# Attention stage: the per-token sum of squares for the group norm moves from a ones-matmul to PE transposes and an accumulating ScalarE copy

A Trainium2 kernel in raw Bass, reviewed for correctness before it was run.

## The reference

~~~python
import numpy as np
import jax
import jax.numpy as jnp
def _softmax(x, axis=-1):
    return jax.nn.softmax(x, axis=axis)
def _gelu(x):
    return jax.nn.gelu(x, approximate=True)
def _silu(x):
    return jax.nn.silu(x)
def _sigmoid(x):
    return jax.nn.sigmoid(x)
def _layernorm(x, axis=-1, eps=1e-05):
    m = jnp.mean(x, axis=axis, keepdims=True)
    v = jnp.var(x, axis=axis, keepdims=True)
    return (x - m) / jnp.sqrt(v + eps)
def _scatter_add(tgt, idx, src, axis=0):
    return tgt.at[idx].add(src)
def _segment_sum(src, seg, n):
    return jax.ops.segment_sum(src, seg, n)
kernel_name = 'mk_adaln_attn_ffn_d1_seqx_r8_b8c92d'
def setup_inputs(seed: int=0):
    np.random.seed(seed)
    _w = jnp.asarray
    def _rec_inputs():
        import jax
        import jax.numpy as jnp
        _rk = jax.random.key(seed)
        x = -0.000125 + 0.9999 * jax.random.normal(jax.random.fold_in(_rk, 1), (128, 32, 512), jnp.float32)
        _lenS = 32 - jax.random.randint(jax.random.fold_in(_rk, 7), (128,), 0, max(1, 32 // 4) + 1, jnp.int32)
        _lenS2 = 32 - jax.random.randint(jax.random.fold_in(_rk, 8), (128,), 0, max(1, 32 // 4) + 1, jnp.int32)
        cond_128 = 0.0061147 + 1.02565 * jax.random.normal(jax.random.fold_in(_rk, 11), (128, 128), jnp.float32)
        fside_S_0 = -0.022604 + 0.987366 * jax.random.normal(jax.random.fold_in(_rk, 12), (32,), jnp.float32)
        return (x, cond_128, fside_S_0)
    x, cond_128, fside_S_0 = _rec_inputs()
    def _L0_cond_setup():
        import jax, jax.numpy as jnp
        import numpy as np
        K = 8
        T = 1.0
        D_EMBD = 128
        IN_C = 32
        OUT_C = 32
        BS = 32
        H = 512
        HID = 128
        key = jax.random.key(seed)
        ks = jax.random.split(key, 10)
        s = lambda fan_in: 1.0 / np.sqrt(fan_in)
        return {'x': jax.random.normal(ks[0], (BS, IN_C, H), dtype=jnp.float32), 'embedding': jax.random.normal(ks[1], (BS, D_EMBD), dtype=jnp.float32), 'W0': jax.random.normal(ks[2], (D_EMBD, HID), dtype=jnp.float32) * s(D_EMBD), 'b0': jnp.zeros((HID,), dtype=jnp.float32), 'W1': jax.random.normal(ks[3], (HID, HID), dtype=jnp.float32) * s(HID), 'b1': jnp.zeros((HID,), dtype=jnp.float32), 'W2': jax.random.normal(ks[4], (HID, K), dtype=jnp.float32) * s(HID), 'b2': jnp.zeros((K,), dtype=jnp.float32), 'weight': jax.random.normal(ks[5], (K, OUT_C, IN_C, 1), dtype=jnp.float32) * s(IN_C), 'bias_k': jax.random.normal(ks[6], (K, OUT_C), dtype=jnp.float32) * 0.1}
    _L0_cond_all = _L0_cond_setup()
    _L0_cond_in = {k: v for k, v in _L0_cond_all.items() if k in ('W0', 'b0', 'W1', 'b1', 'W2', 'b2', 'weight', 'bias_k')}
    del _L0_cond_all
    def _L0_attn_setup():
        import jax, jax.numpy as jnp
        import numpy as np
        from jax import lax
        H = 64
        P = 64
        N = 128
        G = 8
        K = 4
        D_MODEL = 512
        I = H * P
        GN = G * N
        CONV_DIM = I + 2 * GN
        PROJ = I + CONV_DIM + H
        EPS = 1e-05
        GROUP_SIZE = I // G
        def _reference_tuple_inner(hidden_states, in_proj_w, conv_weight, conv_bias, dt_bias, A_log, D, norm_weight, out_proj_w):
            B, L, _ = hidden_states.shape
            proj = jnp.einsum('bld,pd->blp', hidden_states, in_proj_w)
            gate = proj[..., :I]
            hbc = proj[..., I:I + CONV_DIM]
            dt = proj[..., -H:]
            pad = jnp.pad(hbc, ((0, 0), (K - 1, 0), (0, 0)))
            conv = conv_bias
            for k in range(K):
                conv = conv + pad[:, k:k + L, :] * conv_weight[:, k]
            xBC = jax.nn.silu(conv)
            x = xBC[..., :I].reshape(B, L, H, P)
            Bm = xBC[..., I:I + GN].reshape(B, L, G, N)
            Cm = xBC[..., I + GN:].reshape(B, L, G, N)
            hpg = H // G
            B_h = jnp.repeat(Bm, hpg, axis=2)
            C_h = jnp.repeat(Cm, hpg, axis=2)
            dt_p = jax.nn.softplus(dt + dt_bias)
            A = -jnp.exp(A_log)
            dA = jnp.exp(dt_p * A)
            dtx = dt_p[..., None] * x
            def step(state, inp):
                dA_t, dtx_t, B_t, C_t = inp
                state = state * dA_t[..., None, None] + dtx_t[..., None] * B_t[:, :, None, :]
                y_t = jnp.einsum('bhpn,bhn->bhp', state, C_t)
                return (state, y_t)
            xs = (jnp.moveaxis(dA, 1, 0), jnp.moveaxis(dtx, 1, 0), jnp.moveaxis(B_h, 1, 0), jnp.moveaxis(C_h, 1, 0))
            state0 = jnp.zeros((B, H, P, N), jnp.float32)
            final_state, ys = lax.scan(step, state0, xs)
            y = jnp.moveaxis(ys, 0, 1) + x * D[None, None, :, None]
            y = y.reshape(B, L, I)
            yg = y.reshape(B, L, G, GROUP_SIZE)
            var = jnp.mean(yg * yg, axis=-1, keepdims=True)
            yn = (yg * lax.rsqrt(var + EPS)).reshape(B, L, I) * norm_weight
            yn = yn * jax.nn.silu(gate)
            out = jnp.einsum('bli,di->bld', yn, out_proj_w)
            conv_state_new = jnp.moveaxis(hbc[:, L - (K - 1):, :], 1, 2)
            return (out, conv_state_new, final_state)
        key = jax.random.key(seed)
        ks = jax.random.split(key, 6)
        B, L = (2, 256)
        s = 0.02
        return {'hidden_states': jax.random.normal(ks[0], (B, L, D_MODEL), jnp.float32), 'in_proj_w': jax.random.normal(ks[1], (PROJ, D_MODEL), jnp.float32) * s, 'conv_weight': jax.random.normal(ks[2], (CONV_DIM, K), jnp.float32) * s, 'conv_bias': jnp.zeros((CONV_DIM,), jnp.float32), 'dt_bias': jnp.ones((H,), jnp.float32), 'A_log': jnp.log(jnp.arange(1, H + 1, dtype=jnp.float32)), 'D': jnp.ones((H,), jnp.float32), 'norm_weight': jnp.ones((I,), jnp.float32), 'out_proj_w': jax.random.normal(ks[3], (D_MODEL, I), jnp.float32) * s}
    _L0_attn_all = _L0_attn_setup()
    _L0_attn_in = {k: v for k, v in _L0_attn_all.items() if k in ('in_proj_w', 'conv_weight', 'conv_bias', 'dt_bias', 'A_log', 'D', 'norm_weight', 'out_proj_w')}
    del _L0_attn_all
    def _L0_cond2_setup():
        import jax, jax.numpy as jnp
        import numpy as np
        from jax import lax
        N, C_IN, L = (32, 32, 512)
        C_OUT, K, GROUPS = (32, 9, 4)
        C_DIM, PAD, STRIDE = (128, 4, 1)
        key = jax.random.key(seed)
        k1, k2, k3, k4, k5 = jax.random.split(key, 5)
        x = jax.random.normal(k1, (N, C_IN, L), dtype=jnp.float32)
        c = jax.random.normal(k2, (N, C_DIM), dtype=jnp.float32)
        weight = jax.random.normal(k3, (C_OUT, C_IN // GROUPS, K), dtype=jnp.float32)
        c_weight = jax.random.normal(k4, (C_OUT, C_DIM), dtype=jnp.float32)
        bias = jax.random.normal(k5, (C_OUT,), dtype=jnp.float32)
        return {'x': x, 'c': c, 'weight': weight, 'c_weight': c_weight, 'bias': bias}
    _L0_cond2_all = _L0_cond2_setup()
    _L0_cond2_in = {k: v for k, v in _L0_cond2_all.items() if k in ('weight', 'c_weight')}
    del _L0_cond2_all
    def _L0_ffn_setup():
        import jax, jax.numpy as jnp
        import numpy as np
        B_L, B_H = (4, 8)
        LIN_SLOPE, LIN_INTER, EST_T = (1.0, 0.0, 64.0)
        BATCH, SEQ, IN_F, OUT_F = (4, 256, 512, 512)
        MAX_BITS = 8
        def dequant_kbit(qweight, lut, bit):
            O, I32 = (qweight.shape[1], qweight.shape[2])
            shifts = jnp.arange(32, dtype=jnp.int32)
            idx = jnp.zeros((O, I32 * 32), dtype=jnp.int32)
            for p in range(bit):
                bits = (qweight[p][:, :, None] >> shifts & 1).reshape(O, I32 * 32)
                idx = idx | bits << p
            return jnp.take_along_axis(lut, idx, axis=1)
        key = jax.random.key(seed)
        k = jax.random.split(key, 5)
        x = jax.random.normal(k[0], (BATCH, SEQ, IN_F), dtype=jnp.float32)
        qweight = jax.random.randint(k[1], (MAX_BITS, OUT_F, IN_F // 32), 0, 2147483647, dtype=jnp.int32)
        lut4 = jax.random.normal(k[2], (OUT_F, 2 ** B_L), dtype=jnp.float32) * 0.02
        lut8 = jax.random.normal(k[3], (OUT_F, 2 ** B_H), dtype=jnp.float32) * 0.02
        bias = jax.random.normal(k[4], (OUT_F,), dtype=jnp.float32) * 0.01
        return {'x': x, 'qweight': qweight, 'lut4': lut4, 'lut8': lut8, 'bias': bias}
    _L0_ffn_all = _L0_ffn_setup()
    _L0_ffn_in = {k: v for k, v in _L0_ffn_all.items() if k in ('qweight', 'lut4', 'lut8', 'bias')}
    del _L0_ffn_all
    return {'x': x, 'cond_128': cond_128, 'fside_S_0': fside_S_0, 'L0_cond_W0': _L0_cond_in['W0'], 'L0_cond_b0': _L0_cond_in['b0'], 'L0_cond_W1': _L0_cond_in['W1'], 'L0_cond_b1': _L0_cond_in['b1'], 'L0_cond_W2': _L0_cond_in['W2'], 'L0_cond_b2': _L0_cond_in['b2'], 'L0_cond_weight': _L0_cond_in['weight'], 'L0_cond_bias_k': _L0_cond_in['bias_k'], 'L0_attn_in_proj_w': _L0_attn_in['in_proj_w'], 'L0_attn_conv_weight': _L0_attn_in['conv_weight'], 'L0_attn_conv_bias': _L0_attn_in['conv_bias'], 'L0_attn_dt_bias': _L0_attn_in['dt_bias'], 'L0_attn_A_log': _L0_attn_in['A_log'], 'L0_attn_D': _L0_attn_in['D'], 'L0_attn_norm_weight': _L0_attn_in['norm_weight'], 'L0_attn_out_proj_w': _L0_attn_in['out_proj_w'], 'L0_cond2_weight': _L0_cond2_in['weight'], 'L0_cond2_c_weight': _L0_cond2_in['c_weight'], 'L0_ffn_qweight': _L0_ffn_in['qweight'], 'L0_ffn_lut4': _L0_ffn_in['lut4'], 'L0_ffn_lut8': _L0_ffn_in['lut8'], 'L0_ffn_bias': _L0_ffn_in['bias']}
def reference(x, cond_128, fside_S_0, L0_cond_W0, L0_cond_b0, L0_cond_W1, L0_cond_b1, L0_cond_W2, L0_cond_b2, L0_cond_weight, L0_cond_bias_k, L0_attn_in_proj_w, L0_attn_conv_weight, L0_attn_conv_bias, L0_attn_dt_bias, L0_attn_A_log, L0_attn_D, L0_attn_norm_weight, L0_attn_out_proj_w, L0_cond2_weight, L0_cond2_c_weight, L0_ffn_qweight, L0_ffn_lut4, L0_ffn_lut8, L0_ffn_bias):
    import jax
    import jax.numpy as jnp
    def _L0_cond_ref(x, embedding, W0, b0, W1, b1, W2, b2, weight, bias_k):
        import jax, jax.numpy as jnp
        import numpy as np
        K = 8
        T = 1.0
        D_EMBD = 128
        IN_C = 32
        OUT_C = 32
        BS = 32
        H = 512
        HID = 128
        h = jax.nn.gelu(embedding @ W0 + b0, approximate=False)
        h = jax.nn.gelu(h @ W1 + b1, approximate=False)
        att = jax.nn.softmax((h @ W2 + b2) / T, axis=-1)
        agg_w = jnp.einsum('bk,koi->boi', att, weight[..., 0])
        agg_b = att @ bias_k
        out = jnp.einsum('boi,bih->boh', agg_w, x) + agg_b[:, :, None]
        return out
    def _L0_attn_ref(hidden_states, in_proj_w, conv_weight, conv_bias, dt_bias, A_log, D, norm_weight, out_proj_w):
        import jax, jax.numpy as jnp
        import numpy as np
        from jax import lax
        H = 64
        P = 64
        N = 128
        G = 8
        K = 4
        D_MODEL = 512
        I = H * P
        GN = G * N
        CONV_DIM = I + 2 * GN
        PROJ = I + CONV_DIM + H
        EPS = 1e-05
        GROUP_SIZE = I // G
        def _reference_tuple_inner(hidden_states, in_proj_w, conv_weight, conv_bias, dt_bias, A_log, D, norm_weight, out_proj_w):
            B, L, _ = hidden_states.shape
            proj = jnp.einsum('bld,pd->blp', hidden_states, in_proj_w)
            gate = proj[..., :I]
            hbc = proj[..., I:I + CONV_DIM]
            dt = proj[..., -H:]
            pad = jnp.pad(hbc, ((0, 0), (K - 1, 0), (0, 0)))
            conv = conv_bias
            for k in range(K):
                conv = conv + pad[:, k:k + L, :] * conv_weight[:, k]
            xBC = jax.nn.silu(conv)
            x = xBC[..., :I].reshape(B, L, H, P)
            Bm = xBC[..., I:I + GN].reshape(B, L, G, N)
            Cm = xBC[..., I + GN:].reshape(B, L, G, N)
            hpg = H // G
            B_h = jnp.repeat(Bm, hpg, axis=2)
            C_h = jnp.repeat(Cm, hpg, axis=2)
            dt_p = jax.nn.softplus(dt + dt_bias)
            A = -jnp.exp(A_log)
            dA = jnp.exp(dt_p * A)
            dtx = dt_p[..., None] * x
            def step(state, inp):
                dA_t, dtx_t, B_t, C_t = inp
                state = state * dA_t[..., None, None] + dtx_t[..., None] * B_t[:, :, None, :]
                y_t = jnp.einsum('bhpn,bhn->bhp', state, C_t)
                return (state, y_t)
            xs = (jnp.moveaxis(dA, 1, 0), jnp.moveaxis(dtx, 1, 0), jnp.moveaxis(B_h, 1, 0), jnp.moveaxis(C_h, 1, 0))
            state0 = jnp.zeros((B, H, P, N), jnp.float32)
            final_state, ys = lax.scan(step, state0, xs)
            y = jnp.moveaxis(ys, 0, 1) + x * D[None, None, :, None]
            y = y.reshape(B, L, I)
            yg = y.reshape(B, L, G, GROUP_SIZE)
            var = jnp.mean(yg * yg, axis=-1, keepdims=True)
            yn = (yg * lax.rsqrt(var + EPS)).reshape(B, L, I) * norm_weight
            yn = yn * jax.nn.silu(gate)
            out = jnp.einsum('bli,di->bld', yn, out_proj_w)
            conv_state_new = jnp.moveaxis(hbc[:, L - (K - 1):, :], 1, 2)
            return (out, conv_state_new, final_state)
        return _reference_tuple_inner(hidden_states, in_proj_w, conv_weight, conv_bias, dt_bias, A_log, D, norm_weight, out_proj_w)[0]
    def _L0_cond2_ref(x, c, weight, c_weight, bias):
        import jax, jax.numpy as jnp
        import numpy as np
        from jax import lax
        N, C_IN, L = (32, 32, 512)
        C_OUT, K, GROUPS = (32, 9, 4)
        C_DIM, PAD, STRIDE = (128, 4, 1)
        out = lax.conv_general_dilated(x, weight, window_strides=(STRIDE,), padding=[(PAD, PAD)], dimension_numbers=('NCH', 'OIH', 'NCH'), feature_group_count=GROUPS)
        ctx = jnp.einsum('nd,od->no', c, c_weight)
        out = out + ctx[:, :, None] + bias[None, :, None]
        return out
    def _L0_ffn_ref(x, qweight, lut4, lut8, bias):
        import jax, jax.numpy as jnp
        import numpy as np
        B_L, B_H = (4, 8)
        LIN_SLOPE, LIN_INTER, EST_T = (1.0, 0.0, 64.0)
        BATCH, SEQ, IN_F, OUT_F = (4, 256, 512, 512)
        MAX_BITS = 8
        def dequant_kbit(qweight, lut, bit):
            O, I32 = (qweight.shape[1], qweight.shape[2])
            shifts = jnp.arange(32, dtype=jnp.int32)
            idx = jnp.zeros((O, I32 * 32), dtype=jnp.int32)
            for p in range(bit):
                bits = (qweight[p][:, :, None] >> shifts & 1).reshape(O, I32 * 32)
                idx = idx | bits << p
            return jnp.take_along_axis(lut, idx, axis=1)
        e = jnp.linalg.norm(x, axis=-1) * LIN_SLOPE + LIN_INTER
        mask = e > EST_T
        w_l = dequant_kbit(qweight, lut4, B_L)
        w_h = dequant_kbit(qweight, lut8, B_H)
        y_l = jnp.einsum('bsi,oi->bso', x, w_l)
        y_h = jnp.einsum('bsi,oi->bso', x, w_h)
        y = jnp.where(mask[..., None], y_h, y_l) + bias
        return y
    x = x + _L0_attn_ref(_L0_cond_ref(x, cond_128, L0_cond_W0, L0_cond_b0, L0_cond_W1, L0_cond_b1, L0_cond_W2, L0_cond_b2, L0_cond_weight, L0_cond_bias_k), L0_attn_in_proj_w, L0_attn_conv_weight, L0_attn_conv_bias, L0_attn_dt_bias, L0_attn_A_log, L0_attn_D, L0_attn_norm_weight, L0_attn_out_proj_w)
    x = x + _L0_ffn_ref(_L0_cond2_ref(x, cond_128, L0_cond2_weight, L0_cond2_c_weight, fside_S_0), L0_ffn_qweight, L0_ffn_lut4, L0_ffn_lut8, L0_ffn_bias)
    return x
_drawn_inputs = setup_inputs
def setup_inputs(seed=0):
    import zlib
    import numpy as np
    out = dict(_drawn_inputs(seed))
    spreads = {'L0_cond_b0': (0.0, 0.8),
     'L0_cond_b1': (0.0, 0.8),
     'L0_cond_b2': (0.0, 2.0),
     'L0_attn_conv_bias': (0.0, 0.1),
     'L0_attn_dt_bias': (1.0, 0.6),
     'L0_attn_D': (1.0, 0.6),
     'L0_attn_norm_weight': (1.0, 0.6)}
    factors = {'L0_cond_W0': 4.013,
     'L0_cond_W1': 3.731,
     'L0_cond_W2': 3.563,
     'L0_cond_bias_k': 8.0,
     'L0_attn_conv_weight': 8.0,
     'L0_attn_A_log': 64.0,
     'L0_ffn_bias': 63.846}
    for name, (base, spread) in spreads.items():
        noise = np.random.default_rng([zlib.crc32(name.encode()), seed]).standard_normal(out[name].shape)
        drawn = base * np.exp(spread * noise) if base else spread * noise
        out[name] = jnp.asarray(drawn.astype(out[name].dtype))
    for name, factor in factors.items():
        out[name] = (out[name] * factor).astype(out[name].dtype)
    return out
~~~

## The kernel before

This version passed the check below.

Parts that the change does not touch are left out, as marked.

~~~python
from contextlib import ExitStack
import concourse.bass as bass
from concourse import mybir
F32 = mybir.dt.float32
F32R = mybir.dt.float32r
I32 = mybir.dt.int32
U8 = mybir.dt.uint8
ALU = mybir.AluOpType
ACT = mybir.ActivationFunctionType
AX = mybir.AxisListType
ds = bass.ds
P = 128
NB, L, DM = 128, 32, 512
TOK = NB * L
BLK = 512
NBLK = TOK // BLK
TT = BLK // P
BT = P // L
KC = DM // P
H, HP, NS, G = 64, 64, 128, 8
INNER = H * HP
GN = G * NS
CONV = INNER + 2 * GN
HG = H // G
GI = INNER // G
CT = GI // P
TAPS = 4
EPS = 1e-5
NEXP = 8
NCODE = 256
OT = DM // P
NIT = G * NBLK
NW4, NW8 = 15, 17
NLOW = 16
KW = 9
R = 4
NQ = (KW - 1 + R - 1) // R + 1
MW = P + NQ - 1
CG = 8
NSQ = 2
NCBQ = KW * R
MASK_T2 = 64.0 * 64.0 * (1.0 + 2.0 ** -23)
DECAY_FLOOR = -200.0
LOGA_CAP = 85.0
PASSES = ((0, 0), (0, 1), (1, 0))
NCV = 2 + CT
NPJ_ALL = NCV + CT
NWC = NCV + CT + KC
SEGB = TT * HG * L // 512
NSTAGE = 4
PREP = 8
NLD, NLD2 = 10, 4
TOP = 163808
LINE = 512
NEARLY = 9
RAW_AT = TOP - 4 * (TOK + 2 * TT * DM)
WT_BYTES = 4 * NPJ_ALL * 2 * DM
HT_BYTES = 4 * 2 * KC * BLK
# ... lines 59 to 61 left out
CTX_AT = X2_AT + 4 * TT * DM
BIAS_AT = CTX_AT + 4 * TOK
PROJ_BANK = (0, 1, 2, 0, 1, 2, 0, 1, 2, 0)
# ... lines 65 to 94 left out
def mix_part(nc, a, sh, ctx):
    def sem(name):
        return ctx.enter_context(nc.semaphore(name))
# ... lines 98 to 147 left out
    TURN = (3, 6, 7, 4, 6, 7, 4, 5, 4, 5, 6, 4, 3, 7)
    TURN_AFTER = (0, 0, 0, 0, 2, 3, 4, 0, 7, 8, 0, 0, 0, 0)
# ... lines 150 to 265 left out
    def gpsimd_part(pool):
        pool.memset(sh.ident[:, :], 0.0).then_inc(s_const, 1)
        pool.wait_ge(s_const, 1)
        pool.affine_select(out=sh.ident[:, :], in_=sh.ident[:, :], compare_op=ALU.not_equal, fill=1.0,
# ... lines 270 to 279 left out
        pool.iota(sh.code_no[:, :], pattern=[[1, NLOW]], base=0, channel_multiplier=0,
                  allow_small_or_imprecise_dtypes=True).then_inc(s_const, 1)
        pool.memset(sh.mask_cb[:, :], 1.0).then_inc(s_const, 1)
        pool.memset(sh.mask_gt[:, :], 1.0).then_inc(s_const, 1)
# ... lines 284 to 294 left out
        pool.memset(sh.neg_half[:, :], -0.5).then_inc(s_const, 1)
        pool.memset(sh.ones[:, :], 1.0).then_inc(s_const, 1)
        pool.memset(byte_ones[:, :], 1).then_inc(s_const, 1)
    def tensor_part(pe):
# ... lines 299 to 314 left out
        pe.transpose(p_mlp[:, 0:NB], cond[:, :], sh.ident[:, :])
        pe.transpose(p_mlp[:, NB:NB + L], cw[:, :], sh.ident[0:L, 0:L]).then_inc(s_pe, 1)
        warm(1)
        pe.wait_ge(s_dve, 2)
        pe.wait_ge(s_net[0], 32)
        pe.matmul(p_mlp[:, 256:256 + NB], w0[:, :], cond_t[:, :], start=True, stop=True).then_inc(s_pe, 1)
        pe.matmul(p_h[0][:, 0:L], cond_t[:, :], cw_t[:, :], start=True, stop=True).then_inc(s_pe, 1)
        warm(2)
        pe.wait_ge(s_act, 1)
        pe.wait_ge(s_net[1], 32)
        pe.matmul(p_mlp[:, 384:384 + NB], w1[:, :], h1[:, :], start=True, stop=True).then_inc(s_pe, 1)
        turn(0)
        pe.wait_ge(s_act, 2)
        pe.wait_ge(s_net[2], 32)
        pe.matmul(p_mlp[:, 192:192 + NEXP], h2[:, :], w2[:, :], start=True, stop=True).then_inc(s_pe, 1)
        turn(1)
        warm(1)
        pe.wait_ge(s_dve, 6)
        pe.transpose(p_agg[0][0:NEXP, 0:NB], att[:, :], sh.ident[:, :]).then_inc(s_pe, 1)
        turn(2)
        pe.wait_ge(s_dve, 7)
        pe.wait_ge(s_exp, 32)
        pe.matmul(p_mlp[:, 208:208 + L], att_t[:, :], bias_k[:, :], start=True, stop=True).then_inc(s_pe, 1)
        for u in range(2):
            ins = pe.matmul(p_agg[u][:, :], att_p[:, :], experts[:, u * 512:(u + 1) * 512],
# ... lines 340 to 446 left out
    def scalar_part(act):
# ... lines 448 to 454 left out
        def weight_high(n):
            act.wait_ge(s_wps, n + 1)
            dst, src = high_of(n)
            act.activation(dst, src, ACT.Copy).then_inc(s_whi, 1)
        act.wait_ge(s_pe, 4)
        act.activation(h2[:, :], p_mlp[:, 384:384 + NB], ACT.Gelu, bias=b1[:, :]).then_inc(s_act, 1)
# ... lines 461 to 477 left out
        act.wait_ge(s_const, 14)
        act.activation(sh.mask_gtr[:, :], sh.mask_gt[:, :], ACT.Copy).then_inc(s_neg, 1)
        def evict_dt(j):
            u = j % 2
# ... lines 482 to 496 left out
        def high(j, k):
            if k == 0:
                act.wait_ge(s_hst[j % 2], 16 * (j // 2) + 16)
            act.wait_ge(s_hp, KC * j + k + 1)
            act.activation(ht[j % 2][:, 0, k, :], p_h[k][:, :], ACT.Copy).then_inc(s_hi, 1)
        def low_plane(b):
            act.activation(sh.low_bits[:, b, :, :].rearrange("p t (w k s) -> p t w k s", s=8, k=4), by_position(bits[:, b, :, :]),
                           ACT.Copy).then_inc(s_plane, 1)
        for jj in range(NBLK // 2):
            j = 2 * jj
# ... lines 507 to 519 left out
            else:
                act.wait_ge(s_pe, 9)
                act.activation(wdt_t[:, 0, :, :].rearrange("p k h -> p (k h)"), p_wdt[:, 0:KC * H], ACT.Copy).then_inc(s_act, 1)
                weight_high(4)
                weight_high(5)
# ... lines 525 to 542 left out
            if jj == 2:
                act.wait_ge(s_bits, 4)
                act.activation(sh.hi[:, :, :].rearrange("p t (w k s) -> p t w k s", s=8, k=4), by_position(bits[:, 4, :, :]),
                               ACT.Copy).then_inc(s_plane, 1)
                act.wait_ge(s_plane, 5)
            if jj == 0:
# ... lines 549 to 560 left out
    def vector_part(dve):
        bit_words = bits[:, :, :, :].rearrange("p n t i -> p (n t i)").bitcast(I32)
        WORDS = OT * DM // 4
# ... lines 564 to 589 left out
        dve.wait_ge(s_pe, 5)
        dve.tensor_tensor(logit[:, :], p_mlp[:, 192:192 + NEXP], b2[:, :], ALU.add).then_inc(s_dve, 1)
        dve.wait_ge(s_dve, 3)
        dve.tensor_reduce(nmax[:, :], logit[:, :], axis=AX.X, op=ALU.max, negate=True).then_inc(s_dve, 1)
        dve.wait_ge(s_act, 3)
        dve.reciprocal(erec[:, :], esum[:, :]).then_inc(s_dve, 1)
        dve.wait_ge(s_dve, 5)
        dve.tensor_scalar(att[:, :], att[:, :], erec[:, :], None, ALU.mult).then_inc(s_dve, 1)
        dve.wait_ge(s_pe, 6)
        dve.tensor_copy(att_t[:, :], p_agg[0][0:NEXP, 0:NB])
# ... lines 600 to 604 left out
        dve.wait_ge(s_side, 16)
        dve.tensor_tensor(ctxb[:, :], p_h[0][:, 0:L], side[:, :], ALU.add).then_inc(s_dve, 1)
        def weight_low(n):
            dve.wait_ge(s_whi, n + 1)
# ... lines 609 to 657 left out
        def decode(jj):
# ... lines 659 to 706 left out
            if jj == 2:
                dve.wait_ge(s_neg, 3)
                dve.tensor_scalar(sh.neg_a[:, :], sh.neg_a[:, :], -1.0, None, ALU.mult).then_inc(s_neg, 1)
            join(2, lb, lc, 13)
            if jj < OT - 1:
# ... lines 712 to 718 left out
        softplus(NBLK // 2 - 1)
        weight_low(12)
        weight_low(13)
        dve.wait_ge(s_hst[0], 16 * (NBLK // 2) + 16)
        dve.wait_ge(s_neg, 4)
        dve.wait_ge(s_dt, NBLK // 2)
    return sync_part, gpsimd_part, tensor_part, scalar_part, vector_part
def attend_part(nc, a, sh, ctx):
    def sem(name):
        return ctx.enter_context(nc.semaphore(name))
    place = Places(nc, next_place(nc), RAW_AT)
    sb = place.take
    sh.stage_at = place.at
    stage = [sb(f"stage{n}", [P, DM]) for n in range(NSTAGE)]
    wt, ht, acc = sh.wt, sh.ht, sh.acc
    sh.wot_at = place.at
    wot = sb("wot", [P, 2, CT, DM], F32R)
    sh.wnext_at = place.at
    wnext = sb("wnext", [P, 2, 2, DM], F32R)
    cvw = sb("cvw", [P, NCV, TAPS])
    cvb = sb("cvb", [P, NCV])
    dsk = sb("dsk", [P, CT])
    nw = sb("nw", [P, CT])
    xc, z, y = sh.xc, sh.z, sh.y
    adt = sb("adt", [P, TT, HG])
    adts = sb("adts", [P, 2, TT * HG], F32R)
    rv = sb("rv", [P, TT])
    r = sb("r", [P, TT])
    here = sb("here", [P, DM], U8)
    warm = sb("warm", [P, 1])
    gy_at = sh.gy_at = place.skip_to_line_of(sh.wot_at)
    gy = sb("gy", [P, CT, 2, BLK], F32R)
    sh.segr_at = place.skip_to_line_of(sh.mask_gtr_at)
    segr = sb("segr", [P, 2, TT * HG, L], F32R)
    decay = y[:, CT // 2:, :].rearrange("p c n -> p (c n)").rearrange("p (t h l) -> p t h l", t=TT, h=HG)
    sh.cbm_at = place.at
    cbm = sb("cbm", [P, TT, P])
    sh.cbm_flat = cbm[:, :, :].rearrange("p t n -> p (t n)")
    sh.dtx_at = place.at
    dtx = sb("dtx", [P, TT, GI])
    m = nc.alloc_sbuf_tensor_at("m", [P, HG, TT, P], F32, offset=gy_at)
    leaf = stage[2:] + sh.leaf8
    sh.stage, sh.wot = stage, wot
    sh.acc_at = TOP + WT_BYTES + HT_BYTES
    bank = sh.bank
    XT, SEG, CB, YB, OUT, SSQ, NEXT = (3, 4, 5, 7), (5, 7), 6, (6, 7, 4, 5), (2, 3, 4, 5), 6, (0, 1)
    s_raw = [sem(f"s2_raw{u}") for u in range(2)]
    s_nps = sem("s2_nps")
    s_nhi = sem("s2_nhi")
    s_nlo = sem("s2_nlo")
    s_nst = sem("s2_nst")
    s_wt = [sem(f"s2_wt{n}") for n in range(NCV + CT)]
    s_wot = sem("s2_wot")
    sh.s_wt, sh.s_wot = s_wt, s_wot
    s_cvp = sem("s2_conv_params")
    s_dnp = sem("s2_d_norm_params")
    s_ht = sem("s2_ht")
    s_accin = sem("s2_accin")
    s_xin = [sem(f"s2_xin{t}") for t in range(TT)]
    s_xsort = sem("s2_x_sorted")
    s_accst = sh.s_accst
    s_proj = sem("s2_proj")
    s_tap = sem("s2_tap")
    s_cvstep = sem("s2_cvstep")
    s_conv = sem("s2_conv")
    s_silu = sem("s2_silu")
    s_z = sem("s2_z")
    s_adt = sem("s2_adt")
    s_segr = sem("s2_segr")
    s_seg = sem("s2_seg")
    s_exp = sem("s2_exp")
    s_xt = sem("s2_xt")
    s_dtx = sem("s2_dtx")
    s_cb = sem("s2_cb")
    s_cbm = sem("s2_cbm")
    s_yp = sem("s2_yp")
    s_y = sem("s2_y")
    s_u = sem("s2_u")
    s_uhi = sem("s2_uhi")
    s_ulo = sem("s2_ulo")
    s_sq = sem("s2_sq")
    s_sqsum = sem("s2_sqsum")
    s_ssq = sem("s2_ssq")
    s_rv = sem("s2_rv")
    s_r = sem("s2_r")
    s_out = sem("s2_out")
    s_acc = sem("s2_acc")
    s_w8 = sem("s2_w8")
    s_w8go = sem("s2_w8_operands_ready")
    NCP, NDP = 6, 3
    NPJ = NCV + CT
    cw = a["L0_attn_conv_weight"]
    cb = a["L0_attn_conv_bias"].rearrange("(c o) -> c o", o=1)
    d_v = a["L0_attn_D"].rearrange("(g c u) -> u g c", g=G, u=2)
    nw_v = a["L0_attn_norm_weight"].rearrange("(g c p) -> g p c", g=G, p=P)
    def load_conv_params(g, queue):
        for lo, n, c0 in ((0, 1, INNER + g * NS), (1, 1, INNER + GN + g * NS), (2, CT, g * GI)):
            queue.dma_start(cvw[:, lo:lo + n, :], cw[ds(c0, n * P), :].rearrange("(c p) k -> p c k", p=P)).then_inc(s_cvp, 16)
            queue.dma_start(cvb[:, lo:lo + n], cb[ds(c0, n * P), :].rearrange("(c p) o -> p (c o)", p=P)).then_inc(s_cvp, 16)
    def first_params(sp):
        sp.sem_inc(s_accst, 16)
        sp.sem_inc(s_ht, 16)
        load_conv_params(0, sp)
        load_d_norm(0, sp)
    sh.first_params = first_params
    def load_d_norm(g, queue):
        for u in range(2):
            queue.dma_start(dsk[u * HP:(u + 1) * HP, :], d_v[u, ds(g, 1), :].to_broadcast([HP, CT])).then_inc(s_dnp, 16)
        queue.dma_start(nw[:, :], nw_v[ds(g, 1)].rearrange("o p c -> p (o c)")).then_inc(s_dnp, 16)
    def sync_part(sp):
        acc_v = sh.acc_d.rearrange("(j t p) d -> j p t d", t=TT, p=P)
        def load_h(j):
            sp.dma_start(ht[:, :, :, :].rearrange("p a k n -> p (a k n)").bitcast(F32), sh.h_d[j]).then_inc(s_ht, 16)
# ... lines 832 to 904 left out
    def gpsimd_part(pool):
        def scan_products(it):
            for half in range(2):
                pool.wait_ge(s_adt, 4 * it + 3 + half)
                pool.wait_ge(s_seg, SEGB * it + SEGB)
                pool.tensor_tensor(segr[:, half, :, :], adts[:, half, :].bitcast(F32).unsqueeze(2).to_broadcast([P, TT * HG, L]),
                                   sh.mask_le[:, :].unsqueeze(1).to_broadcast([P, TT * HG, L]), ALU.mult).then_inc(s_segr, 1)
        def root(it):
            pool.wait_ge(s_rv, it + 2)
            pool.tensor_tensor(r[:, :], rv[:, :], sh.neg_half[:, 0:TT], ALU.pow).then_inc(s_r, 1)
        scan_products(0)
        pool.wait_ge(s_segr, 4)
# ... lines 917 to 927 left out
        for s in range(R):
# ... lines 929 to 932 left out
            for q in range(NQ):
                for r_out in range(R):
                    k = R * q + s - r_out
                    if 0 <= k < KW:
                        pool.tensor_tensor(sh.cbq[rows, q, r_out, :].rearrange("p (g o) -> p g o", o=CG),
                                           sh.cbn[rows, :, k].unsqueeze(1).to_broadcast([L, L // CG, CG]), same,
                                           ALU.mult).then_inc(sh.s_cbq, 1)
                        spread += 1
            pool.wait_ge(sh.s_cbq, spread)
# ... lines 942 to 950 left out
    def tensor_part(pe):
        def attend(g, j, prepare):
            it = NBLK * g + j
            def project(n):
                pe.wait_ge(s_wt[n], 16 * g + 16)
                pb = bank[PROJ_BANK[n]]
                for q, (l, rr) in enumerate(PASSES):
                    for k in range(KC):
# ... lines 959 to 961 left out
            def turn_x(t):
                for c in range(CT):
                    ins = pe.transpose(bank[XT[t]][:, c * P:(c + 1) * P], xc[:, 2 + c, t * P:(t + 1) * P], sh.ident[:, :])
                ins.then_inc(s_xt, 1)
            def scan(c):
                for t in range(TT):
                    if c == 0:
                        pe.wait_ge(s_dtx, TT * it + t + 1)
                    for u in range(2):
                        h = 2 * c + u
                        ins = pe.matmul(bank[YB[c]][u * HP:(u + 1) * HP, t * P:(t + 1) * P], dtx[:, t, h * HP:(h + 1) * HP],
                                        m[:, h, t, :], start=True, stop=True)
                ins.then_inc(s_yp, 1)
            pe.wait_ge(s_ht, 16 * it + 16)
# ... lines 976 to 984 left out
            pe.wait_ge(s_silu, NCV * it + 2)
            pe.wait_ge(s_rv, it + 1)
            pe.wait_ge(s_y, CT * it + CT)
            for t in range(TT):
                ins = pe.matmul(bank[CB][:, t * P:(t + 1) * P], xc[:, 0, t * P:(t + 1) * P], xc[:, 1, t * P:(t + 1) * P],
                                start=True, stop=True)
            ins.then_inc(s_cb, 1)
            pe.wait_ge(s_segr, 2 * it + 4)
            pe.wait_ge(s_acc, TT * it + TT)
            for q in range(SEGB):
                for half in range(2):
                    ins = pe.matmul(bank[SEG[q]][:, :], sh.mask_gtr[:, :],
                                    segr[:, half, q * 2 * HG:(q + 1) * 2 * HG, :].rearrange("p h l -> p (h l)"),
                                    start=(half == 0), stop=(half == 1))
# ... lines 999 to 1001 left out
                project(NCV + c)
            pe.wait_ge(s_silu, NCV * it + NCV)
            pe.wait_ge(s_exp, SEGB * it + SEGB)
            for t in range(TT):
                turn_x(t)
            for u in range(2 if prepare else 0):
                pe.wait_ge(s_raw[u], 16 * it + 16)
                pe.wait_ge(s_z, CT * it + CT + 1 + u)
                for k in range(KC):
                    ins = pe.transpose(bank[NEXT[u]][:, k * P:(k + 1) * P], stage[u][:, k * P:(k + 1) * P], sh.ident[:, :])
                ins.then_inc(s_nps, 1)
            if not prepare:
                pe.wait_ge(s_conv, NCV * it + NCV)
                project(NCV + CT - 2)
            pe.wait_ge(s_cbm, it + 1)
            pe.wait_ge(s_exp, SEGB * it + SEGB)
            for c in range(CT):
                scan(c)
            pe.wait_ge(s_z, CT * it + CT + 1)
            if prepare:
                pe.wait_ge(s_nlo, 2 * it + 1)
            project(NCV + CT - 1)
            pe.wait_ge(s_z, CT * it + CT + 3)
            if prepare:
                pe.wait_ge(s_nlo, 2 * it + 2)
            for c in range(CT):
                if c == CT - 1:
                    pe.wait_ge(s_y, CT * it + CT + 3)
                    pe.wait_ge(s_sqsum, (CT - 1) * (it + 1))
                    for t in range(TT):
                        ins = pe.matmul(bank[SSQ][:, t * NSQ:(t + 1) * NSQ], y[:, 0, t * P:(t + 1) * P], sh.ones[:, 0:NSQ],
                                        start=True, stop=True)
                    ins.then_inc(s_ssq, 1)
                pe.wait_ge(s_ulo, CT * it + c + 1)
                for t in range(TT):
                    if c == 0 and t >= 2:
                        pe.wait_ge(s_y, CT * it + CT + t + 1)
                    for q, (l, rr) in enumerate(PASSES):
                        ins = pe.matmul(bank[OUT[t]][:, :], gy[:, c, l, t * P:(t + 1) * P], wot[:, rr, c, :],
                                        start=(c == 0 and q == 0), stop=(c == CT - 1 and q == 2))
                    if c == CT - 1:
                        ins.then_inc(s_out, 1)
        with pe.Fori(0, G - 1) as g:
            with pe.Fori(0, NBLK) as j:
                attend(g, j, True)
        with pe.Fori(0, NBLK) as j:
            attend(G - 1, j, False)
        pe.wait_ge(s_z, CT * NIT + CT)
        pe.wait_ge(sh.s_cbq, NCBQ)
        pe.wait_ge(sh.s_halo, 2)
        pe.wait_ge(sh.s_x2p[0][0], 16 * R)
        for t in range(2):
            conv2(pe, bank[t], sh.x2p0, sh.cbq, t).then_inc(sh.s_cv, 1)
    def scalar_part(act):
        def attend(g, j, prepare, first=False):
            it = NBLK * g + j
            def silu(n):
                act.wait_ge(s_conv, NCV * it + n + 1)
                act.activation(xc[:, n, :], xc[:, n, :], ACT.Silu).then_inc(s_silu, 1)
            def gate(c):
                act.wait_ge(s_proj, NPJ * it + NCV + c + 1)
                act.activation(z[:, c, :], bank[PROJ_BANK[NCV + c]][:, :], ACT.Silu).then_inc(s_z, 1)
            def high(c):
                act.wait_ge(s_u, CT * it + c + 1)
                act.activation(gy[:, c, 0, :], z[:, c, :], ACT.Copy).then_inc(s_uhi, 1)
                act.activation(y[:, c, :], y[:, c, :], ACT.Square).then_inc(s_sq, 1)
            act.activation(warm[:, :], sh.ones[:, 0:1], ACT.Silu)
            for n in range(NCV):
                act.wait_ge(s_proj, NPJ * it + n + 1)
                if n == 0:
                    act.wait_ge(s_cvp, 16 * NCP * g + 16 * NCP)
                act.activation(xc[:, n, :], bank[PROJ_BANK[n]][:, :], ACT.Identity, bias=cvb[:, n:n + 1],
                               scale=cvw[:, n, TAPS - 1:TAPS]).then_inc(s_tap, 1)
                if 0 < n < NCV - 1:
                    silu(n - 1)
            for q in range(SEGB):
                act.wait_ge(s_seg, SEGB * it + SEGB + q + 1)
                act.activation(decay[:, 2 * q:2 * q + 2, :, :].rearrange("p t h l -> p (t h l)"),
                               bank[SEG[q]][:, :], ACT.Exp).then_inc(s_exp, 1)
            silu(NCV - 2)
            silu(NCV - 1)
            gate(0)
            gate(1)
            gate(2)
            for u in range(2 if prepare else 0):
                act.wait_ge(s_nps, 2 * it + u + 1)
                act.wait_ge(s_nst, 32 * it + 32)
                act.activation(wnext[:, u, 0, :], bank[NEXT[u]][:, :], ACT.Copy).then_inc(s_nhi, 1)
            high(0)
            high(1)
            gate(3)
            high(2)
            high(3)
            if first:
                act.wait_ge(s_accst, 16 * it + 16)
                for t in range(TT):
                    act.wait_ge(s_xin[t], 16 * it + 16)
                    act.activation(acc[:, t, :].rearrange("p (r m) -> p r m", r=R), z[:, t, :].rearrange("p (m r) -> p r m", r=R),
                                   ACT.Copy).then_inc(s_xsort, 1)
        with act.Fori(0, NBLK) as j:
            attend(0, j, True, first=True)
        with act.Fori(1, G - 1) as g:
            with act.Fori(0, NBLK) as j:
                attend(g, j, True)
        with act.Fori(0, NBLK) as j:
            attend(G - 1, j, False)
    def vector_part(dve):
        lut8 = sh.lut8[:, :, :].rearrange("p t c -> p (t c)").bitcast(I32)
        la, lb, lc, ld = (x[:, :] for x in leaf)
        def attend(wt_tile, gl, j, prepare, first=False):
            g = G // OT * wt_tile + gl
            it = NBLK * g + j
            def w8_step(done):
                dve.wait_ge(s_w8, NW8 * it + done + 1)
            def pair(n, dst, done):
                w8_step(done)
                dve.tensor_scalar(dst.bitcast(I32), sh.mask0[:, wt_tile, :], lut8[:, ds(NLOW * it + 2 * n + 1, 1)],
                                  lut8[:, ds(NLOW * it + 2 * n, 1)], ALU.bitwise_and, ALU.bitwise_xor).then_inc(s_w8, 1)
            def join(b, dst, src, done=None):
                if done is not None:
                    w8_step(done)
                    dve.sem_inc(s_w8go, 1)
                dve.copy_predicated(dst, sh.low_bits[:, b, wt_tile, :], src).then_inc(s_w8, 1)
            def find_here(done):
# ... lines 1126 to 1129 left out
            dve.tensor_tensor(adt[:, :, :], sh.dt[:, ds(TT * j, TT), ds(HG * g, HG)],
                              sh.neg_a[:, ds(HG * g, HG)].unsqueeze(1).to_broadcast([P, TT, HG]), ALU.mult).then_inc(s_adt, 1)
            dve.wait_ge(s_adt, 4 * it + 1)
            dve.tensor_scalar(adt[:, :, :], adt[:, :, :], DECAY_FLOOR, None, ALU.max).then_inc(s_adt, 1)
# ... lines 1134 to 1138 left out
            def spread_cb():
                dve.wait_ge(s_cb, it + 1)
                dve.tensor_tensor(cbm[:, :, :], bank[CB][:, :].rearrange("p (t n) -> p t n", t=TT),
                                  sh.mask_cb[:, :].unsqueeze(1).to_broadcast([P, TT, P]), ALU.mult).then_inc(s_cbm, 1)
            for n in range(NCV):
                if n == NCV - 1:
                    spread_cb()
                dve.wait_ge(s_tap, NCV * it + n + 1)
                for k in range(1, TAPS):
                    src = bank[PROJ_BANK[n]][:, :].rearrange("p (b l) -> p b l", l=L)[:, :, 0:L - k]
                    dst = xc[:, n, :].rearrange("p (b l) -> p b l", l=L)[:, :, k:L]
                    ins = dve.scalar_tensor_tensor(dst, src, cvw[:, n, TAPS - 1 - k:TAPS - k], dst, ALU.mult, ALU.add)
                    if k < TAPS - 1:
                        ins.then_inc(s_cvstep, 1)
# ... lines 1153 to 1163 left out
            def scan_matrix(t):
                dve.wait_ge(s_exp, SEGB * it + t // 2 + 1)
                dve.tensor_tensor(m[:, :, t, :].rearrange("p h (c l) -> p h c l", l=L),
                                  cbm[:, t, :].rearrange("p (c l) -> p c l", l=L).unsqueeze(1).to_broadcast([P, HG, BT, L]),
                                  decay[:, t, :, :].unsqueeze(2).to_broadcast([P, HG, BT, L]), ALU.mult)
            def times_dt(t):
                dve.wait_ge(s_xt, TT * it + t + 1)
                dve.tensor_tensor(dtx[:, t, :].rearrange("p (h c) -> p h c", h=HG),
                                  bank[XT[t]][:, :].rearrange("p (h c) -> p h c", h=HG),
                                  sh.dt[:, ds(TT * j + t, 1), ds(HG * g, HG)].rearrange("p o h -> p (o h)").unsqueeze(2).to_broadcast([P, HG, HP]),
                                  ALU.mult).then_inc(s_dtx, 1)
            dve.wait_ge(s_cbm, it + 1)
            for t in range(TT):
# ... lines 1177 to 1179 left out
            for u in range(2 if prepare else 0):
                dve.wait_ge(s_nhi, 2 * it + u + 1)
                dve.tensor_tensor(wnext[:, u, 1, :], bank[NEXT[u]][:, :], wnext[:, u, 0, :].bitcast(F32),
                                  ALU.subtract).then_inc(s_nlo, 1)
            def low(c):
                dve.wait_ge(s_uhi, CT * it + c + 1)
                dve.tensor_tensor(gy[:, c, 1, :], z[:, c, :], gy[:, c, 0, :].bitcast(F32), ALU.subtract).then_inc(s_ulo, 1)
            for c in range(CT):
                dve.wait_ge(s_yp, CT * it + c + 1)
                if c == 0:
                    dve.wait_ge(s_dnp, 16 * NDP * g + 16 * NDP)
                dve.scalar_tensor_tensor(y[:, c, :], xc[:, 2 + c, :], dsk[:, c:c + 1], bank[YB[c]][:, :],
                                         ALU.mult, ALU.add).then_inc(s_y, 1)
                dve.wait_ge(s_z, CT * it + CT + c + 1)
                dve.wait_ge(s_y, CT * it + CT + c + 1)
                dve.scalar_tensor_tensor(z[:, c, :], z[:, c, :], nw[:, c:c + 1], y[:, c, :], ALU.mult, ALU.mult).then_inc(s_u, 1)
                if c > 0:
                    low(c - 1)
            def add_squares(c, done):
                dve.wait_ge(s_sq, CT * it + c + 1)
                if c > 1:
                    dve.wait_ge(s_sqsum, (CT - 1) * it + c - 1)
                w8_step(done)
                dve.tensor_tensor(y[:, 0, :], y[:, 0, :], y[:, c, :], ALU.add).then_inc(s_sqsum, 1)
            add_squares(1, 5)
            low(CT - 1)
            join(1, la, lb)
            add_squares(2, 6)
            join(1, lc, ld)
            add_squares(3, 7)
            pair(4, lb, 6)
            pair(5, ld, 7)
            join(2, la, lc)
            join(1, lb, ld, 9)
            pair(6, lc, 10)
            pair(7, ld, 11)
            dve.wait_ge(s_ssq, it + 1)
            w8_step(13)
            dve.tensor_scalar(rv[:, :], bank[SSQ][:, 0:TT * NSQ].rearrange("p (t n) -> p t n", t=TT)[:, :, 0], 1.0 / GI, EPS,
                              ALU.mult, ALU.add).then_inc(s_rv, 1)
            join(1, lc, ld)
            join(2, lb, lc, 14)
            join(3, la, lb, 15)
            w8_step(16)
            dve.sem_inc(s_w8go, 1)
            dve.copy_predicated(sh.w8[:, wt_tile, :], here[:, :], la).then_inc(s_w8, 1)
            dve.wait_ge(s_r, it + 1)
            if not first:
                dve.wait_ge(s_accin, 16 * (it - NBLK) + 16)
            for t in range(TT):
                dve.wait_ge(s_out, TT * it + t + 1)
                if first:
                    dve.wait_ge(s_xsort, TT * it + t + 1)
                dve.scalar_tensor_tensor(acc[:, t, :], bank[OUT[t]][:, :], r[:, t:t + 1], acc[:, t, :],
                                         ALU.mult, ALU.add).then_inc(s_acc, 1)
        with dve.Fori(0, NBLK) as j:
            attend(0, 0, j, True, first=True)
        with dve.Fori(0, NBLK) as j:
            attend(0, 1, j, True)
        for wt_tile in range(1, OT):
            with dve.Fori(0, G // OT - (wt_tile == OT - 1)) as gl:
                with dve.Fori(0, NBLK) as j:
                    attend(wt_tile, gl, j, True)
        with dve.Fori(0, NBLK) as j:
            attend(OT - 1, G // OT - 1, j, False)
    def open_gpsimd(pool):
        pool.sem_inc(s_segr, 2)
    def open_tensor(pe):
        pe.sem_inc(s_seg, SEGB)
    def open_scalar(act):
        act.sem_inc(s_z, CT)
    def open_vector(dve):
        dve.sem_inc(s_y, CT)
        dve.sem_inc(s_acc, TT)
        dve.sem_inc(s_rv, 1)
        dve.sem_inc(s_w8, 1)
    return ((open_gpsimd, open_tensor, open_scalar, open_vector),
            (sync_part, gpsimd_part, tensor_part, scalar_part, vector_part))
def mix_and_attend(nc, a, sh):
    with ExitStack() as ctx:
        sh.bank = sh.p_cv + [ctx.enter_context(nc.psum_tensor(f"bank{n}", [P, 512], F32)) for n in range(2, 8)]
# ... lines 1261 to 1295 left out
def stage3(nc, a, sh, out):
    with ExitStack() as ctx:
        def sb(name, shape, dt=F32):
            return ctx.enter_context(nc.sbuf_tensor(name, shape, dt))
        def sem(name):
            return ctx.enter_context(nc.semaphore(name))
# ... lines 1302 to 1316 left out
        p_ss = [ctx.enter_context(nc.psum_tensor(f"p_ss{u}", [P, 512], F32)) for u in range(2)]
        p_y = [[ctx.enter_context(nc.psum_tensor(f"p_y{u}{q}", [P, 512], F32)) for q in range(2)] for u in range(2)]
        p_tr = p_y[1] + p_ss + p_y[1] + [p_ss[1], p_y[0][1]]
        READ_OUT = (0, 0, 0, 0, 1, 2, 4, 0)
# ... lines 1321 to 1337 left out
        NJJ = NBLK // 2
        TILES = [(u, t) for u in range(2) for t in range(TT)]
# ... lines 1340 to 1345 left out
        with nc.Block() as block:
# ... lines 1347 to 1383 left out
            def _(pool):
# ... lines 1385 to 1390 left out
                def with_bias(jj, u, t):
# ... lines 1392 to 1394 left out
                    pool.tensor_tensor(xb[:, t, :].rearrange("p (m r) -> p m r", r=R), x2[u][:, t, :, :].rearrange("p r m -> p m r"),
                                       bias[:, :].rearrange("p (m r) -> p m r", r=R), ALU.add).then_inc(s_xb, 1)
                low(0, 0, 0)
                low(0, 0, 1)
# ... lines 1399 to 1408 left out
            def _(pe):
# ... lines 1410 to 1426 left out
                def squares(jj, u, t):
                    pe.wait_ge(s_sqs, no(jj, u, t) + 3)
                    pe.wait_ge(s_hot, 2 * no(jj, u, t) + 2)
                    pe.matmul(p_ss[t % 2][:, 0:NSQ], sqs[t % 2][:, :], sh.ones[:, 0:NSQ], start=True, stop=True).then_inc(s_ss, 1)
                def ffn(jj, u, t):
                    pe.wait_ge(s_x3lo, no(jj, u, t) + 3)
# ... lines 1433 to 1452 left out
            def _(act):
                def weights_high(q):
                    for r in range(R):
                        act.wait_ge(s_wps, R * q + r + 1)
                        act.activation(wq[:, q, 0, r, :], p_tr[R * q + r][:, :], ACT.Copy).then_inc(s_whi, 1)
                def tile(j, t):
                    act.wait_ge(s_x3, TT * j + t + 3)
                    act.wait_ge(s_y, TT * j + t + 1)
                    act.activation(x3t[:, 0, t, :, :], x3[t % 2][:, :, :], ACT.Copy).then_inc(s_x3hi, 1)
                    act.wait_ge(s_sqs, TT * j + t + 1)
                    act.activation(sq[t % 2][:, :, :], x3[t % 2][:, :, :], ACT.Square).then_inc(s_sq, 1)
# ... lines 1464 to 1473 left out
            def _(dve):
# ... lines 1475 to 1484 left out
                def context(jj, u, t):
                    dve.wait_ge(s_cv, no(jj, u, t) + 1)
                    dve.wait_ge(s_x3lo, no(jj, u, t) + 1)
                    dve.tensor_tensor(x3[t % 2][:, :, :].rearrange("p r (b o) -> p r b o", o=L),
                                      p_cv[t % 2][:, :].rearrange("p (b r o) -> p r b o", r=R, o=L),
                                      ctxb[:, ds(no(jj, u, t) * P, P)].rearrange("p (b o) -> p b o", o=L).unsqueeze(1).to_broadcast([P, R, BT, L]),
                                      ALU.add).then_inc(s_x3, 1)
                def norm(jj, u, t):
                    dve.wait_ge(s_sq, no(jj, u, t) + 1)
                    dve.wait_ge(s_hot, 2 * no(jj, u, t) + 2)
                    dve.tensor_reduce(sqs[t % 2][:, :], sq[t % 2][:, :, :].rearrange("p r n -> p n r"), axis=AX.X, op=ALU.add).then_inc(s_sqs, 1)
                def choose(jj, u, t):
                    dve.wait_ge(s_ss, no(jj, u, t) + 1)
# ... lines 1498 to 1500 left out
                def finish(jj, u, t):
# ... lines 1502 to 1506 left out
                    dve.scalar_tensor_tensor(res[u][:, t, :], p_y[t % 2][0][:, :], cold[:, t:t + 1], xb[:, t, :],
                                             ALU.mult, ALU.add).then_inc(s_half, 1)
                    dve.wait_ge(s_half, no(jj, u, t) + 1)
                    dve.wait_ge(s_y, no(jj, u, t) + 1 + TT)
                    dve.scalar_tensor_tensor(res[u][:, t, :], p_y[t % 2][1][:, :], hot[:, t:t + 1], res[u][:, t, :],
                                             ALU.mult, ALU.add).then_inc(s_fin, 1)
                context(0, 0, 0)
                weights_low(0)
# ... lines 1515 to 1530 left out
def build(nc, a, out):
    sh = Shared()
    with ExitStack() as ctx:
        def sb(name, shape, dt=F32):
            return ctx.enter_context(nc.sbuf_tensor(name, shape, dt))
# ... lines 1536 to 1542 left out
        def sem(name):
            return ctx.enter_context(nc.semaphore(name))
# ... lines 1545 to 1554 left out
        sh.p_cv = [ctx.enter_context(nc.psum_tensor(f"p_cv{u}", [P, 512], F32)) for u in range(2)]
# ... lines 1556 to 1572 left out
        def sb2(name, shape, dt=F32):
            return attn.enter_context(nc.sbuf_tensor(name, shape, dt))
# ... lines 1575 to 1587 left out
        sh.h_d = nc.dram_tensor("h_d", (NBLK, P, 2 * KC * BLK), F32).ap()
        sh.acc_d = nc.dram_tensor("acc_d", (TOK, DM), F32).ap()
        sh.aggb_d = nc.dram_tensor("aggb_d", (2, NB, L), F32).ap()
        sh.ctxb_d = nc.dram_tensor("ctxb_d", (NB, L), F32).ap()
        sh.wt_d = nc.dram_tensor("wt_d", (G, NWC, P, 2 * KC * P), F32).ap()
        sh.w4_d = nc.dram_tensor("w4_d", (P, OT * DM), F32).ap()
# ... lines 1594 to 1596 left out
_INS = ["x", "cond_128", "fside_S_0", "L0_cond_W0", "L0_cond_b0", "L0_cond_W1", "L0_cond_b1", "L0_cond_W2", "L0_cond_b2",
# ... lines 1598 to 1600 left out
def kernel(**inputs):
# ... lines 1602 to 1606 left out
    for name in _INS:
        v = np.ascontiguousarray(inputs[name])
        arrays[f"in_{name}"] = v
        aps[name] = nc.dram_tensor(f"in_{name}", v.shape, mybir.dt.from_np(v.dtype), kind="ExternalInput").ap()
    out = nc.dram_tensor("out_0", (NB, L, DM), F32, kind="ExternalOutput").ap()
# ... lines 1612 to 1615 left out
~~~

## The change

The group RMS norm needs, for each token, the sum of squared `y` over the 512 channels of a group. The tensor engine now transposes the four 128-token tiles of the folded squares `y[:, 0, :]` into the `SSQ` bank, instead of multiplying them by a column of ones. The scalar engine copies each transposed tile to a scratch tile and collects its row sum in `ssum` through `accum_out`. The vector engine then forms `rv` from the four columns of `ssum`, and a new semaphore `s_sqturn` links the transposes to the copies.

~~~diff
--- before.py
+++ after.py
@@ -745,8 +745,9 @@
     rv = sb("rv", [P, TT])
     r = sb("r", [P, TT])
     here = sb("here", [P, DM], U8)
     warm = sb("warm", [P, 1])
+    ssum = sb("ssum", [P, TT])
     gy_at = sh.gy_at = place.skip_to_line_of(sh.wot_at)
     gy = sb("gy", [P, CT, 2, BLK], F32R)
     sh.segr_at = place.skip_to_line_of(sh.mask_gtr_at)
     segr = sb("segr", [P, 2, TT * HG, L], F32R)
@@ -755,8 +756,9 @@
     cbm = sb("cbm", [P, TT, P])
     sh.cbm_flat = cbm[:, :, :].rearrange("p t n -> p (t n)")
     sh.dtx_at = place.at
     dtx = sb("dtx", [P, TT, GI])
+    spill = sb("spill", [P, P])
     m = nc.alloc_sbuf_tensor_at("m", [P, HG, TT, P], F32, offset=gy_at)
     leaf = stage[2:] + sh.leaf8
     sh.stage, sh.wot = stage, wot
     sh.acc_at = TOP + WT_BYTES + HT_BYTES
@@ -797,8 +799,9 @@
     s_uhi = sem("s2_uhi")
     s_ulo = sem("s2_ulo")
     s_sq = sem("s2_sq")
     s_sqsum = sem("s2_sqsum")
+    s_sqturn = sem("s2_squares_turned")
     s_ssq = sem("s2_ssq")
     s_rv = sem("s2_rv")
     s_r = sem("s2_r")
     s_out = sem("s2_out")
@@ -1028,11 +1031,10 @@
                 if c == CT - 1:
                     pe.wait_ge(s_y, CT * it + CT + 3)
                     pe.wait_ge(s_sqsum, (CT - 1) * (it + 1))
                     for t in range(TT):
-                        ins = pe.matmul(bank[SSQ][:, t * NSQ:(t + 1) * NSQ], y[:, 0, t * P:(t + 1) * P], sh.ones[:, 0:NSQ],
-                                        start=True, stop=True)
-                    ins.then_inc(s_ssq, 1)
+                        ins = pe.transpose(bank[SSQ][:, t * P:(t + 1) * P], y[:, 0, t * P:(t + 1) * P], sh.ident[:, :])
+                    ins.then_inc(s_sqturn, 1)
                 pe.wait_ge(s_ulo, CT * it + c + 1)
                 for t in range(TT):
                     if c == 0 and t >= 2:
                         pe.wait_ge(s_y, CT * it + CT + t + 1)
@@ -1091,8 +1093,13 @@
             high(1)
             gate(3)
             high(2)
             high(3)
+            act.wait_ge(s_sqturn, it + 1)
+            act.wait_ge(s_rv, it + 1)
+            for t in range(TT):
+                ins = act.activation(spill[:, :], bank[SSQ][:, t * P:(t + 1) * P], ACT.Copy, accum_out=ssum[:, t:t + 1])
+            ins.then_inc(s_ssq, 1)
             if first:
                 act.wait_ge(s_accst, 16 * it + 16)
                 for t in range(TT):
                     act.wait_ge(s_xin[t], 16 * it + 16)
@@ -1214,10 +1221,9 @@
             pair(6, lc, 10)
             pair(7, ld, 11)
             dve.wait_ge(s_ssq, it + 1)
             w8_step(13)
-            dve.tensor_scalar(rv[:, :], bank[SSQ][:, 0:TT * NSQ].rearrange("p (t n) -> p t n", t=TT)[:, :, 0], 1.0 / GI, EPS,
-                              ALU.mult, ALU.add).then_inc(s_rv, 1)
+            dve.tensor_scalar(rv[:, :], ssum[:, :], 1.0 / GI, EPS, ALU.mult, ALU.add).then_inc(s_rv, 1)
             join(1, lc, ld)
             join(2, lb, lc, 14)
             join(3, la, lb, 15)
             w8_step(16)
~~~

## The check

The check is the build for the chip, then a run in the instruction-level simulator with its race detector on. The run must end, and the outputs must be finite and agree with the reference within bounds. The ways it can end:

A. it passes
B. a data race: two accesses to the same memory (SBUF, PSUM or DRAM) that nothing orders, a PSUM bank conflict among them
C. a semaphore race: a wait that different increments can meet, or an increment or clear that is not ordered with a wait and can change what the wait sees
D. deadlock or hang: instructions wait on each other for ever, whether the build finds the cycle, the simulator stops, or the run times out
E. NaN or inf turns up in an output or on the way
F. wrong values: finite, but they differ from the reference by more than the check allows
G. a read of memory that was never written or still holds another tile's data, or an access out of bounds
H. the build refuses the kernel: no space, an operand or instruction that the hardware rules do not allow, or a check of the builder such as low-precision accumulation
I. the chip stops the program with an error

## The review, before the run

**Bank 6 (`CB`, `SSQ` and `YB[0]`).** This bank needs the closest look, because the old matmul touched 8 columns and the transposes fill all 512.
- Before the transposes, `scan(0)` wrote the bank and DVE read it for `y[:, 0, :]`. PE waits `s_y >= CT*it + CT + 3`. With the opening `CT`, that means y 0, 1 and 2 of this trip are done, so the bank has been read.
- ACT reads the bank after `act.wait_ge(s_sqturn, it + 1)`. The increment sits on the last of the four in-order transposes.
- The next writer is the CB matmul of trip it+1, behind `pe.wait_ge(s_rv, it + 1)`, which is it+2 in that trip. `s_rv` opens at 1, so this is the `rv` of trip it. That `rv` waited for `s_ssq`, which ACT now raises after its last read.
- `OUT` uses banks 2–5, `SEG` 5 and 7, `XT` 3, 4, 5 and 7, and `PROJ_BANK` 0–2. None of them meets ACT in bank 6.

**`y[:, 0, :]`.** The third `add_squares` raises `s_sqsum` to 3*(it+1), and PE waits for exactly that. DVE overwrites y0 in the next trip only after waiting for `s_ssq`, which follows ACT and therefore the transposes. `decay` covers chunks 2 and 3 only.

**`ssum`.** ACT writes four separate columns. The increment on the last copy covers the earlier ones, since the engine completes in order. DVE reads after `dve.wait_ge(s_ssq, it + 1)`. ACT overwrites after `act.wait_ge(s_rv, it + 1)`, which is the previous trip's `rv`, or the opening 1 in trip 0.

**Counts.** `s_sqturn` and `s_ssq` each rise once per trip on every loop path (first, middle, last) and have no opening value. Each has a single incrementing engine. `s_rv` gains a waiter but no writer.

**Deadlock.** ACT waits for `s_sqturn` only after `high(3)`, the last thing the three `add_squares` need from it. PE's remaining needs before the transposes are `s_ulo` up to 3, `s_y` and `s_sqsum`. DVE meets them without `s_ssq`, because `add_squares(3, 7)` and `low(CT - 1)` come before that wait. The `xsort` copies come later and feed only the acc updates, so there is no cycle.

**Layout and numerics.** y0 already folds four chunks, and a row of the transposed tile holds 128 partitions, so the sum covers 512 = `GI` values. Tokens land on partitions with t as column, the layout `rv` had before. The transposes are fp32 into fp32, in the same form as `turn_x`. Four of them share one bank, but nothing accumulates, so clearing the written-bits is harmless. The accumulator adds fp32 results along the free axis, as the Trainium skill's page on ScalarE activation tables says, and it works for any function.

**`spill`.** Four back-to-back ACT copies write the same 512 bytes with no wait between them, and nobody reads the tile. These are writes by one engine in order. The kernel already counts on in-order completion: `scan_matrix` has no increment of its own. It has no visible unsynchronised same-engine overwrite outside PE, and `pair` waits even before overwriting a leaf that DVE itself read. A strict detector could object here.

**Placement.** From `cvw` to `warm`, the visible sizes are 96+24+16+16+128+256+16+16+512+4 = 1084 bytes. `wot` and `wnext` are whole multiples of 512. If `skip_to_line_of` aligns modulo `LINE`, `gy` starts 1536 bytes past `wnext`'s end, and 16 more bytes for `ssum` fit the gap, so `gy_at` and what follows do not move. `spill` adds 512 bytes after `dtx`, below `RAW_AT` = 131040. The slack there, and whether a preload placed at `sh.dtx_at` runs past `dtx`, is in omitted code. `dtx` is 8192 bytes, while a 16-batch `x2p0` row of `MW` = 130 floats would be 8320 if it sat there.

**Least trust:** the `spill` tile, for its repeated overwrite and its address. The visible synchronisation of everything else closes.

Chances: A 0.62, B 0.17, C 0.02, D 0.03, E 0.01, F 0.04, G 0.02, H 0.08, I 0.01

Forecast: A

## The result

The version failed with a data race.

~~~text
RaceCondition: Single-core race (core 0)
WRITE(spill_86) without proper synchronization with prior op WRITE(spill_86) which is Activation instruction #129, but this WRITE is only synchronized with Activation instructions through #128.
Prior Instruction I-2605 : ACT Activation wait:S[s2_rv]>=R[Activation_tmp_2601] out=[dt.float32@spill_86_set:[[128, 128], [1, 128]], dt.float32@ssum_81_set:[[4, 128], [1, 1]]] in=[dt.float32@bank6_set:[[512, 128], [1, 128]], 0, 1, 0] func=ActivationFunctionType.Copy 
Current Instruction I-2606 : ACT Activation out=[dt.float32@spill_86_set:[[128, 128], [1, 128]], dt.float32@ssum_81_set+1:[[4, 128], [1, 1]]] in=[dt.float32@bank6_set+128:[[512, 128], [1, 128]], 0, 1, 0] func=ActivationFunctionType.Copy 
~~~

## The repair

A later version passed the same check. Against the failing version:

~~~diff
--- before.py
+++ after.py
@@ -751,19 +751,18 @@
     gy = sb("gy", [P, CT, 2, BLK], F32R)
     sh.segr_at = place.skip_to_line_of(sh.mask_gtr_at)
     segr = sb("segr", [P, 2, TT * HG, L], F32R)
     decay = y[:, CT // 2:, :].rearrange("p c n -> p (c n)").rearrange("p (t h l) -> p t h l", t=TT, h=HG)
     sh.cbm_at = place.at
     cbm = sb("cbm", [P, TT, P])
     sh.cbm_flat = cbm[:, :, :].rearrange("p t n -> p (t n)")
     sh.dtx_at = place.at
     dtx = sb("dtx", [P, TT, GI])
-    spill = sb("spill", [P, P])
     m = nc.alloc_sbuf_tensor_at("m", [P, HG, TT, P], F32, offset=gy_at)
     leaf = stage[2:] + sh.leaf8
     sh.stage, sh.wot = stage, wot
     sh.acc_at = TOP + WT_BYTES + HT_BYTES
     bank = sh.bank
     XT, SEG, CB, YB, OUT, SSQ, NEXT = (3, 4, 5, 7), (5, 7), 6, (6, 7, 4, 5), (2, 3, 4, 5), 6, (0, 1)
     s_raw = [sem(f"s2_raw{u}") for u in range(2)]
     s_nps = sem("s2_nps")
     s_nhi = sem("s2_nhi")
@@ -1091,19 +1090,19 @@
                 act.activation(wnext[:, u, 0, :], bank[NEXT[u]][:, :], ACT.Copy).then_inc(s_nhi, 1)
             high(0)
             high(1)
             gate(3)
             high(2)
             high(3)
             act.wait_ge(s_sqturn, it + 1)
             act.wait_ge(s_rv, it + 1)
             for t in range(TT):
-                ins = act.activation(spill[:, :], bank[SSQ][:, t * P:(t + 1) * P], ACT.Copy, accum_out=ssum[:, t:t + 1])
+                ins = act.activation(bank[SSQ][:, t * P:(t + 1) * P], bank[SSQ][:, t * P:(t + 1) * P], ACT.Copy, accum_out=ssum[:, t:t + 1])
             ins.then_inc(s_ssq, 1)
             if first:
                 act.wait_ge(s_accst, 16 * it + 16)
                 for t in range(TT):
                     act.wait_ge(s_xin[t], 16 * it + 16)
                     act.activation(acc[:, t, :].rearrange("p (r m) -> p r m", r=R), z[:, t, :].rearrange("p (m r) -> p r m", r=R),
                                    ACT.Copy).then_inc(s_xsort, 1)
         with act.Fori(0, NBLK) as j:
             attend(0, j, True, first=True)
~~~

## Which parts matter

Each of these was run through the same check:

- only the part of the repair at lines 1100 to 1100 (from `ins = act.activation(spill[:, :], bank[SSQ][:, t * P:(t + 1) * P], ACT`) of the failing version: passed the check

## Why

The fault lies in the loop that the change adds to the scalar engine:

`ins = act.activation(spill[:, :], bank[SSQ][:, t * P:(t + 1) * P], ACT.Copy, accum_out=ssum[:, t:t + 1])`

The input moves with `t`, and so does the `ssum` column, but the first output is the whole of `spill` every time. With `TT` = 4, four activations write the same 128 floats on each partition. There is no wait between them, and `ins.then_inc(s_ssq, 1)` attaches an increment to the fourth only. No semaphore orders the second write after the first, the third after the second, or the fourth after the third.

The message shows the first of these pairs. The prior instruction reads `bank6_set` at its start and writes `ssum_81_set`, so it is the copy with `t` = 0; it also carries the `s2_rv` wait. The current one reads `bank6_set+128` and writes `ssum_81_set+1`, so it is `t` = 1. The accumulator columns differ and so do the inputs. The overlap is in `spill_86` alone.

The numbers in the message fit the semaphore chain. In code order, the last activation before the loop is the `Square` of `high(3)`. Its `s_sq` increment is awaited by `add_squares(3, 7)` on the vector engine, which raises `s_sqsum`. The tensor engine waits for that and raises `s_sqturn`, and the scalar engine waits for `s_sqturn`. So the scalar engine knows that its own work up to that `Square` is complete, which would be #128. The first copy is then #129, and no wait before the second copy covers it. That #128 is this `Square` is an inference, since the earlier activations are not all printed.

Between trips the tile is ordered. The first copy of a trip follows `act.wait_ge(s_rv, it + 1)`, and the `rv` of the trip before came after `s_ssq`, which follows the fourth copy. The race is inside one trip.

The run of line 1100 alone decides the repair. That line writes each copy back to the 128 columns of `bank[SSQ]` that it reads, so the four destinations are disjoint and no overlapping pair of writes is left. This removes the unordered overlap itself; it does not hide it.

The new writes need no further semaphore. They follow the transposes through `s_sqturn`. The next writer of bank 6 is the CB matmul behind `pe.wait_ge(s_rv, it + 1)`, and that `rv` follows `s_ssq`. The vector engine now reads `ssum` and not the bank at this point. The output is fp32, which the Trainium skill's PSUM page allows ScalarE to write.

The deletion of `spill = sb("spill", [P, P])` has nothing to do with the fault. With line 1100 alone the tile stays allocated, unused, and the check passes. Its 512 bytes after `dtx` therefore did no harm in that run, where nothing wrote them.

Giving each `t` its own slice of a larger scratch tile, or waiting on a semaphore between the copies, should also remove the race (both not run).

## On a chip

The printed code gives no sign of harm on a chip: the change adds no reader of `spill`, and the values that are used go to separate columns of `ssum`. The Trainium skill's PSUM page also says that ScalarE's queue is strictly first in, first out. No run on a chip is shown, so the view that only the checker objects rests on the code and that page.

## The review in hindsight

The review found the exact place and named `spill` as the part to trust least, with the remark "A strict detector could object here." It then forecast A.

The step that went wrong is "The kernel already counts on in-order completion: `scan_matrix` has no increment of its own." The sentence is true, but it is no precedent for an overwrite. `scan_matrix(t)` writes `m[:, :, t, :]`, a different slice for each `t`, so it relies on order only for completion seen through a later increment. Within a trip it does not overwrite its own output.

The printed code pointed the other way. The vector engine waits on its own `s_adt` before it clamps `adt` in place, on `s_sqsum` before it updates `y[:, 0, :]` again, and in `finish` on `s_half` before it rewrites `res`. The review itself noted that it saw no unsynchronised same-engine overwrite outside PE. Those three steps also read the earlier result, so they say less about a pure overwrite; `pair`, which does not read its destination, waits too. Such waits suggest that the check may ask for one, so B deserved more than 0.17.

The tracing of bank 6, `ssum`, the counts and the absence of a deadlock agrees with the runs.

## What to carry to other kernels

When an instruction is used only for its accumulator output, check the main output as a real write. A scratch tile that a loop rewrites on one engine, with no wait between the writes, was a race to this detector even though nobody reads it. Give each pass its own destination: here, writing back over each pass's own input columns passed, and nothing else needed those columns afterwards. Before taking another line as a precedent for relying on one engine's order, check that it overwrites the same bytes and not merely neighbouring slices.
